# A change to a kernel

A Trainium2 kernel in raw Bass. Each change is traced through the code before it is run; then its result is given, and at the end why.

## The inputs

From the reference program:

~~~python
kernel_name = 'mk_macaron_d1_jaxref_r8_457fb9'
_drawn_inputs = setup_inputs
def setup_inputs(seed: int=0):
    np.random.seed(seed)
    _w = jnp.asarray
    def _L0_attn_setup():
        import jax, jax.numpy as jnp
        import numpy as np
        D_MODEL = 128
        NUM_HEADS = 16
        HEAD_DIM = D_MODEL // NUM_HEADS
        LN_EPS = 1e-05
        def _layernorm(x, gamma, beta):
            mu = jnp.mean(x, axis=-1, keepdims=True)
            var = jnp.mean(jnp.square(x - mu), axis=-1, keepdims=True)
            return (x - mu) * jax.lax.rsqrt(var + LN_EPS) * gamma + beta
        key = jax.random.key(seed)
        ks = jax.random.split(key, 7)
        B, S, D = (2, 256, D_MODEL)
        x = jax.random.normal(ks[0], (B, S, D), dtype=jnp.float32)
        lim1 = 1.0 / np.sqrt(D)
        W1 = jax.random.uniform(ks[1], (D, 4 * D), minval=-lim1, maxval=lim1, dtype=jnp.float32)
        b1 = jax.random.uniform(ks[2], (4 * D,), minval=-lim1, maxval=lim1, dtype=jnp.float32)
        W2 = jax.random.uniform(ks[3], (D, D), minval=-lim1, maxval=lim1, dtype=jnp.float32)
        b2 = jax.random.uniform(ks[4], (D,), minval=-lim1, maxval=lim1, dtype=jnp.float32)
        gamma = jnp.ones((D,), dtype=jnp.float32)
        beta = jnp.zeros((D,), dtype=jnp.float32)
        return {'x': x, 'W1': W1, 'b1': b1, 'W2': W2, 'b2': b2, 'gamma': gamma, 'beta': beta}
    _L0_attn_in = _L0_attn_setup()
    def _L0_ffn_setup():
        import jax, jax.numpy as jnp
        import numpy as np
        D_MODEL = 128
        D_FF = 512
        NUM_EXPERTS = 8
        TOP_K = 2
        B, S = (4, 512)
        key = jax.random.key(seed)
        ks = jax.random.split(key, 7)
        s_dm = 1.0 / np.sqrt(D_MODEL)
        s_ff = 1.0 / np.sqrt(D_FF)
        return {'x': jax.random.normal(ks[0], (B, S, D_MODEL), jnp.float32), 'router_w': jax.random.normal(ks[1], (D_MODEL, NUM_EXPERTS), jnp.float32) * s_dm, 'router_b': jnp.zeros((NUM_EXPERTS,), jnp.float32), 'w1': jax.random.normal(ks[2], (NUM_EXPERTS, D_MODEL, D_FF), jnp.float32) * s_dm, 'b1': jnp.zeros((NUM_EXPERTS, D_FF), jnp.float32), 'w2': jax.random.normal(ks[3], (NUM_EXPERTS, D_FF, D_MODEL), jnp.float32) * s_ff, 'b2': jnp.zeros((NUM_EXPERTS, D_MODEL), jnp.float32)}
    _L0_ffn_in = _L0_ffn_setup()
    _d = {'L0_attn_x': _L0_attn_in['x'], 'L0_attn_W1': _L0_attn_in['W1'], 'L0_attn_b1': _L0_attn_in['b1'], 'L0_attn_W2': _L0_attn_in['W2'], 'L0_attn_b2': _L0_attn_in['b2'], 'L0_attn_gamma': _L0_attn_in['gamma'], 'L0_attn_beta': _L0_attn_in['beta'], 'L0_ffn_router_w': _L0_ffn_in['router_w'], 'L0_ffn_router_b': _L0_ffn_in['router_b'], 'L0_ffn_w1': _L0_ffn_in['w1'], 'L0_ffn_b1': _L0_ffn_in['b1'], 'L0_ffn_w2': _L0_ffn_in['w2'], 'L0_ffn_b2': _L0_ffn_in['b2']}
    _x0 = _d['L0_attn_x']
    _d['L0_attn_x'] = jax.random.normal(jax.random.fold_in(jax.random.key(seed), 1), (8, 256, 128), dtype=_x0.dtype)
    del _x0
    return _d
def setup_inputs(seed=0):
    import zlib
    import numpy as np
    out = dict(_drawn_inputs(seed))
    spreads = {'L0_attn_gamma': (1.0, 0.2),
     'L0_attn_beta': (0.0, 0.1),
     'L0_ffn_router_b': (0.0, 0.1),
     'L0_ffn_b1': (0.0, 0.1),
     'L0_ffn_b2': (0.0, 0.1)}
    factors = {}
    for name, (base, spread) in spreads.items():
        noise = np.random.default_rng([zlib.crc32(name.encode()), seed]).standard_normal(out[name].shape)
        drawn = base * np.exp(spread * noise) if base else spread * noise
        out[name] = jnp.asarray(drawn.astype(out[name].dtype))
    for name, factor in factors.items():
        out[name] = (out[name] * factor).astype(out[name].dtype)
    return out
~~~

## The kernel

This version passes the check below. Parts that the changes do not touch are left out, as marked.

~~~python
from contextlib import ExitStack
import numpy as np
import concourse.bass as bass
from concourse import mybir
F32 = mybir.dt.float32
F32R = mybir.dt.float32r
F16 = mybir.dt.float16
BF16 = mybir.dt.bfloat16
I32 = mybir.dt.int32
U32 = mybir.dt.uint32
ALU = mybir.AluOpType
ACT = mybir.ActivationFunctionType
AX = mybir.AxisListType
P = 128
D = 128
BATCH, SEQ = 8, 256
TOKENS = BATCH * SEQ
TILES = TOKENS // P
TPB = SEQ // P
HEADS, HD = 16, 8
HG = 4
GROUPS = HEADS // HG
REP = 4
EXPERTS, FF = 8, 512
CHUNKS = FF // P
TOPK = 2
SLOT_TILES = 40
MAP_STEP = 8
RING = 4
AHEAD = 5
EPS = 1e-5
RSQRT_SEED = 0x5F3759DF
NEWTON = 3
C_W1, C_W2, C_B1, C_B2 = 0, FF, 2 * FF, 2 * FF + CHUNKS
RECORD = C_B2 + D
class Steps:
    def __init__(self, engine, semaphore):
        self.engine, self.semaphore, self.count, self.turn = engine, semaphore, 0, 0
    def mark(self, instruction):
        instruction.then_inc(self.semaphore, 1)
        self.count += 1
    def settle(self):
        self.engine.wait_ge(self.semaphore, self.turn + self.count)
    def done(self, instruction):
        self.mark(instruction)
        self.settle()
    def enter(self, i, per_turn):
        self.turn, self.start, self.per_turn = i * per_turn, self.count, per_turn
    def leave(self, turns):
        assert self.count - self.start == self.per_turn, (self.count - self.start, self.per_turn)
        self.count, self.turn = self.start + turns * self.per_turn, 0
def wait(engine, semaphore, value):
    if not isinstance(value, int) or value > 0:
        engine.wait_ge(semaphore, value)
def macaron(nc, x, W1, b1, W2, b2, gamma, beta, router_w, router_b, w1, fb1, w2, fb2, out):
    ctx = ExitStack()
    with ctx:
        def sb(name, shape, dt=F32):
            return ctx.enter_context(nc.sbuf_tensor(name, shape, dt))
        def sem(name):
            return ctx.enter_context(nc.semaphore(name))
        xn_rows = nc.dram_tensor("xn_rows", [TOKENS, D], F32).ap()
        y_rows = nc.dram_tensor("y_rows", [TOPK * TOKENS + SLOT_TILES * P, D], F32).ap()
        ident = sb("ident", [P, P])
        ones = sb("ones", [P, P])
        ones_h = sb("ones_h", [P, P], BF16)
        before = sb("before", [P, P], BF16)
# ... lines 68 to 87 left out
        spread = sb("spread", [P, 4, GROUPS, P], F32R)
        X = sb("X", [P, TILES, D])
# ... lines 90 to 94 left out
        LG = sb("LG", [P, TILES, EXPERTS])
# ... lines 96 to 116 left out
        YL = region[:].rearrange("p (t j d) -> p t j d", j=TOPK, d=D)
        A = region[:].rearrange("p (n j q) -> p n j q", j=HG, q=SEQ)
# ... lines 119 to 128 left out
        XG = sb("XG", [P, RING, D])
        XT = sb("XT", [P, RING, P])
        WB = sb("WB", [P, RING, RECORD])
        HT = sb("HT", [P, 2, CHUNKS, P])
        YG = sb("YG", [P, RING, D])
        XTr = HT[:].rearrange("p a c q -> p a (c q)")
        XA = sb("XA", [P, TPB, D])
        xt_hi = sb("xt_hi", [P, SEQ], F32R)
        xt_lo = sb("xt_lo", [P, SEQ], F32R)
        QK = sb("QK", [P, 2, SEQ])
        qk_hi = sb("qk_hi", [P, 2, SEQ], F32R)
        qk_lo = sb("qk_lo", [P, 2, SEQ], F32R)
        uv_pre = sb("uv_pre", [P, TPB, 2 * D])
        U = sb("U", [P, TILES, D])
        XN = U
        VP = sb("VP", [P, 2, TPB, D + 32])
        KS = sb("KS", [P, 2, GROUPS, SEQ], F32R)
        QS = sb("QS", [P, GROUPS, SEQ])
        QM = sb("QM", [P, 2, GROUPS, HG, SEQ], F32R)
        AT = sb("AT", [P, GROUPS, SEQ])
        Z = sb("Z", [P, TPB, D])
        YT = sb("YT", [P, TPB, P])
        zst = sb("zst", [P, TPB, 6])
        z_sum = sb("z_sum", [P, TPB])
        z_diff = sb("z_diff", [P, TPB])
        z_var = sb("z_var", [P, TPB])
# ... lines 155 to 157 left out
        Y = sb("Y", [P, TPB, D])
        PS = ctx.enter_context(nc.psum_tensor("PS", [P, 8, 512], F32))
        names = """made passed loaded router_in  bias_ps bias_out set_up spread_zero dve_own
            ln_x xn_ready x_t_ps x_t_out logits_ps tops_diff exp_top chosen_made counts_ps
            load_made map_ps src_staged xg_t_ps xt_ready w_staged up_ps gelu_out down_ps y_ready y_loaded
            dst_staged x_out x_final ln_ready xn_attn xa_ready x_biased xt_ps xt_split qk_ps qk_act uv_ps uv_biased uv_act qk_split rep_ps rep_out qm_ready
            s_ps s_act av_ps at_out z_ps z_gated z_centred yt_ps yt_out y_ps y_out stored stored_xn""".split()
        S = {n: sem(n) for n in names}
# ... lines 166 to 172 left out
        LOADS = 9
        MADE = 16
# ... lines 175 to 177 left out
        OWN_PER_PAIR = 2 * 17
        QTR = TILES // 4
# ... lines 180 to 199 left out
            def ffn(f):
                for c in range(4):
                    sp.wait_ge(S["xn_ready"], 4 * f + c + 1)
                    sp.dma_start(xn_rows[c * QTR * P:(c + 1) * QTR * P, :].rearrange("(t p) d -> p t d", p=P),
                                 XN[:, c * QTR:(c + 1) * QTR, :]).then_inc(S["stored_xn"], 16)
                for k in range(RING):
                    sp.wait_ge(scattered[k], 16 * (f + 1) * SLOT_TILES // RING)
                for c in range(4):
                    rows = y_rows[c * QTR * P * TOPK:(c + 1) * QTR * P * TOPK, :]
                    sp.dma_start(YL[:, c * QTR:(c + 1) * QTR, :, :],
                                 rows.rearrange("(t p j) d -> p t j d", p=P, j=TOPK)).then_inc(y_back[c], 16)
# ... lines 211 to 217 left out
        def _(pool):
            def make(ins):
                ins.then_inc(made, 1)
            make(pool.memset(ident[:], 0.0))
# ... lines 222 to 225 left out
            make(pool.memset(ones8[:], 1.0))
            make(pool.iota(iota[:], pattern=[[1, P]], base=0, channel_multiplier=0,
                           allow_small_or_imprecise_dtypes=True))
            make(pool.iota(token_id[:], pattern=[[P, TILES]], base=0, channel_multiplier=1,
                           allow_small_or_imprecise_dtypes=True))
            make(pool.iota(rank_of[:], pattern=[[-1, EXPERTS]], base=EXPERTS, channel_multiplier=0,
                           allow_small_or_imprecise_dtypes=True))
            make(pool.iota(spare_row[:], pattern=[[P, SLOT_TILES]], base=TOPK * TOKENS + 1, channel_multiplier=1,
                           allow_small_or_imprecise_dtypes=True))
            make(pool.memset(running[:, 0:1], 0.0))
            pool.wait_ge(made, 11)
            make(pool.affine_select(out=ident[:], in_=ident[:], compare_op=ALU.not_equal, fill=1.0, base=0,
                                    pattern=[[-1, P]], channel_multiplier=1))
            make(pool.affine_select(out=before[:], in_=before[:], compare_op=ALU.is_gt, fill=0.0, base=0,
                                    pattern=[[1, P]], channel_multiplier=-1))
            make(pool.memset(VP[:, :, :, D:D + 32], 0.0))
            make(pool.affine_select(out=quarter[:], in_=quarter[:], compare_op=ALU.is_ge, fill=0.0, base=0,
                                    pattern=[[-32, HG]], channel_multiplier=1))
            pool.wait_ge(made, MADE - 1)
            make(pool.affine_select(out=quarter[:], in_=quarter[:], compare_op=ALU.is_ge, fill=0.0, base=31,
                                    pattern=[[32, HG]], channel_multiplier=-1))
            pool.memset(spread[:].bitcast(F32), 0.0).then_inc(spread_zero, 1)
            pool.wait_ge(loaded, 16 * LOADS)
            pool.tensor_copy(beta_all[:], cols[:, 1:2].to_broadcast([P, P])).then_inc(set_up, 1)
            pool.tensor_scalar(w_out_g[:], w_out[:], cols[:, 0:1], 1.0, ALU.mult, ALU.mult).then_inc(set_up, 1)
            pool.tensor_copy(w_in_hi[:], w_in[:]).then_inc(set_up, 1)
            pool.wait_ge(set_up, 3)
            pool.tensor_tensor(w_in_lo[:], w_in[:], w_in_hi[:].bitcast(F32), ALU.subtract).then_inc(set_up, 1)
            pool.wait_ge(spread_zero, 1)
            pool.wait_ge(made, MADE)
            picks = ident[:].rearrange("p (h d) -> p h d", d=HD)
            for part, copies in enumerate(((0, 1), (2, 3), (0, 2), (1, 3))):
                to = spread[:, part, :, :].rearrange("p g (j r d) -> p (g j) r d", r=REP, d=HD)
                for r in copies:
                    last = pool.tensor_copy(to[:, :, r, :], picks)
            last.then_inc(set_up, 1)
            def ffn(f):
                n0, r0 = f * SLOT_TILES, f * (SLOT_TILES // RING)
                def gather(s, k):
                    pool.wait_ge(S["src_staged"], s + (n0 + 1))
                    pool.sem_inc(S["passed"], 1)
                    pool.indirect_dma_start(XG[:, k, :], None, xn_rows,
                                            bass.IndirectOffsetOnAxis(ap=src_s[k][:], axis=0)).then_inc(gathered[k], 16)
                def scatter(s, k):
                    pool.wait_ge(S["y_ready"], s + (n0 + 1))
                    pool.sem_inc(S["passed"], 1)
                    pool.indirect_dma_start(y_rows, bass.IndirectOffsetOnAxis(ap=dst_s[k][:], axis=0),
                                            YG[:, k, :], None).then_inc(scattered[k], 16)
                def group(g, is_last=False, before_last=False):
                    for k in range(RING):
                        if not is_last and not (before_last and k + AHEAD >= 2 * RING):
                            gather(g * RING + k + AHEAD, (k + AHEAD) % RING)
                        scatter(g * RING + k, k)
                pool.wait_ge(S["stored_xn"], 64 * (f + 1))
                for s in range(AHEAD):
                    gather(s, s % RING)
                group(0)
                with pool.Fori(1, SLOT_TILES // RING - 2) as g:
                    group(g)
                group(SLOT_TILES // RING - 2, before_last=True)
                group(SLOT_TILES // RING - 1, is_last=True)
            def masks(b, par):
                for r in range(2):
                    pool.wait_ge(S["rep_out"], b * 4 + (r + 1))
                    if r == 0:
                        wait(pool, S["s_ps"], (b - 1) * 8)
                    pool.sem_inc(S["passed"], 1)
                    for j in range(HG):
                        last = pool.tensor_scalar(QM[:, par, 2 * r:2 * r + 2, j, :], QS[:, 2 * r:2 * r + 2, :],
                                                  quarter[:, j:j + 1], 1.0, ALU.mult, ALU.mult)
                    last.then_inc(S["qm_ready"], 1)
            def prepare(b):
                wait(pool, S["xt_ps"], b)
                pool.sem_inc(S["passed"], 1)
                pool.tensor_copy(XA[:], XN[:, bass.ds(b * TPB, TPB), :]).then_inc(S["xa_ready"], 1)
            ffn(0)
            pool.wait_ge(S["xn_attn"], 1)
# ... lines 303 to 321 left out
        def _(pe):
            def keep_warm(n, bank=3):
                for _ in range(n):
                    pe.matmul(PS[:, bank, 0:P], ones[:], ones[:], start=True, stop=True)
# ... lines 326 to 342 left out
            def turn_rows(f, c):
                if f == 0:
                    pe.wait_ge(x_in[c], 16)
                else:
                    pe.wait_ge(S["x_final"], 1 if c < 3 else 2)
                wait(pe, S["x_t_out"], 4 * f + c - 1)
                for k in range(QTR):
                    mm = pe.transpose(PS[:, c % 2, k * P:(k + 1) * P], X[:, c * QTR + k, :], ident[:])
                mm.then_inc(S["x_t_ps"], 1)
            def router_products(f, c):
                pe.wait_ge(S["x_t_out"], 4 * f + c + 1)
                for k in range(QTR):
                    t = c * QTR + k
                    mm = pe.matmul(PS[:, 3, t * EXPERTS:(t + 1) * EXPERTS], XTr[:, c % 2, k * P:(k + 1) * P], rw[:],
                                   start=True, stop=True)
                mm.then_inc(S["logits_ps"], 1)
            def ffn(f):
                n0 = f * SLOT_TILES
# ... lines 361 to 375 left out
                for n in range(TOPK * TILES):
                    if n % MAP_STEP == 0:
                        pe.wait_ge(S["load_made"], (TOPK * TILES * f + n) // MAP_STEP + 1)
                    mm = pe.matmul(PS[:, 5, 0:2 * SLOT_TILES], in_tile[:, n, :],
                                   tile_load[:, n, :, :].rearrange("p a s -> p (a s)"),
                                   start=(n == 0), stop=(n == TOPK * TILES - 1))
                mm.then_inc(S["map_ps"], 1)
                keep_warm(12)
                if f == 0:
                    pe.wait_ge(bias_out, 5)
                def turn(s, k, g):
                    pe.wait_ge(gathered[k], (g + (f * SLOT_TILES // RING + 1)) * 16)
                    wait(pe, S["xt_ready"], s + (n0 - 1))
                    pe.transpose(PS[:, k % 2, 0:P], XG[:, k, :], ident[:]).then_inc(S["xg_t_ps"], 1)
                def up(s, k):
                    pe.wait_ge(S["xt_ready"], s + (n0 + 1))
                    pe.wait_ge(S["w_staged"], s + (n0 + 1))
                    wait(pe, S["gelu_out"], (s + (n0 - 1)) * CHUNKS)
                    for c in range(CHUNKS):
                        mm = pe.matmul(PS[:, 2 + k % 2, c * P:(c + 1) * P], WB[:, k, C_W1 + c:C_W1 + FF:CHUNKS],
                                       XT[:, k, :], start=True, stop=True)
                    mm.then_inc(S["up_ps"], 1)
                def down(s, k):
                    wait(pe, S["y_ready"], s + (n0 - 1))
                    for c in range(CHUNKS):
                        pe.wait_ge(S["gelu_out"], (s + n0) * CHUNKS + (c + 1))
                        mm = pe.matmul(PS[:, 4 + k % 2, 0:D], HT[:, k % 2, c, :],
                                       WB[:, k, C_W2 + c * D:C_W2 + (c + 1) * D],
                                       start=(c == 0), stop=(c == CHUNKS - 1))
                    mm.then_inc(S["down_ps"], 1)
                def group(g, is_last):
                    for k in range(RING):
# ... lines 408 to 419 left out
            def project(b, part):
                if part == "turn":
                    pe.wait_ge(S["xa_ready"], b + 1)
                    if isinstance(b, int) and b < 3:
                        wait(pe, S["rep_out"], 4 * (b - 1) + 3)
                    else:
                        pe.wait_ge(S["yt_out"], b - 2)
                    for t in range(TPB):
                        mm = pe.transpose(PS[:, 5, t * P:(t + 1) * P], XA[:, t, :], ident[:])
                    mm.then_inc(S["xt_ps"], 1)
                elif part == "qk":
                    pe.wait_ge(S["xt_split"], b + 1)
                    if isinstance(b, int) and b < 3:
                        wait(pe, S["rep_out"], 4 * b)
                    else:
                        pe.wait_ge(S["y_out"], b - 2)
                    for c in range(2):
                        q = slice((2 + c) * D, (3 + c) * D)
                        for n, (w, m) in enumerate(((w_in_hi, xt_hi), (w_in_hi, xt_lo), (w_in_lo, xt_hi))):
                            mm = pe.matmul(PS[:, 4, c * SEQ:(c + 1) * SEQ], w[:, q], m[:], start=(n == 0), stop=(n == 2))
                    mm.then_inc(S["qk_ps"], 1)
                else:
                    pe.wait_ge(S["rep_out"], b * 4 + 1)
                    wait(pe, S["z_gated"], b * 2 - 2)
                    for t in range(TPB):
                        q = slice(t * P, (t + 1) * P)
                        for n, (m, w) in enumerate(((xt_hi, w_in_hi), (xt_lo, w_in_hi), (xt_hi, w_in_lo))):
                            mm = pe.matmul(PS[:, 4, t * 2 * D:(t + 1) * 2 * D], m[:, q], w[:, 0:2 * D],
                                           start=(n == 0), stop=(n == 2))
                    mm.then_inc(S["uv_ps"], 1)
            def replicate(b, r):
                c, bank = r // 2, (4, 5, 5, 4)[r]
                if r == 0:
                    pe.wait_ge(S["qk_split"], b + 1)
                elif r == 1:
                    wait(pe, S["z_gated"], b * 2 - 3)
                elif r == 2:
                    pe.wait_ge(S["rep_out"], b * 4 + 2)
                else:
                    pe.wait_ge(S["uv_biased"], b + 1)
                for h in range(2):
                    g = 2 * (r % 2) + h
                    pe.matmul(PS[:, bank, h * SEQ:(h + 1) * SEQ], spread[:, 2 * c, g, :], qk_hi[:, c, :],
                              start=True, stop=False)
                    mm = pe.matmul(PS[:, bank, h * SEQ:(h + 1) * SEQ], spread[:, 2 * c + 1, g, :], qk_lo[:, c, :],
                                   start=False, stop=True)
                mm.then_inc(S["rep_ps"], 1)
            def scores(b, par, n):
                g, kt = n // 2, n % 2
                if n % 4 == 0:
                    pe.wait_ge(S["qm_ready"], b * 2 + (n // 4 + 1))
                    pe.wait_ge(S["rep_out"], b * 4 + (n // 4 + 3))
                wait(pe, S["s_act"], b * 8 + (n - 1))
                for h in range(2):
                    mm = pe.matmul(PS[:, 2 * (n % 2) + h, :], KS[:, par, g, kt * P:(kt + 1) * P],
                                   QM[:, par, g, 2 * h:2 * h + 2, :].rearrange("p j q -> p (j q)"),
                                   start=True, stop=True)
                mm.then_inc(S["s_ps"], 1)
            def attend(b, par, g):
                pe.wait_ge(S["uv_act"], b + 1)
                if g % 2 == 0:
                    wait(pe, S["at_out"], b * 2 + (g // 2 - 1))
                pe.wait_ge(S["s_act"], b * 8 + (2 * g + 2))
                for kt in range(TPB):
                    for j in range(HG):
                        h = (HG * g + j) * HD
                        mm = pe.matmul(PS[32 * j:32 * j + 32, 6 + g // 2, (g % 2) * SEQ:(g % 2 + 1) * SEQ],
                                       VP[:, par, kt, h:h + 32], A[:, (2 * g + kt) % 4, j, :],
                                       start=(kt == 0), stop=(kt == TPB - 1), tile_position=(0, 32 * j))
                mm.then_inc(S["av_ps"], 1)
            def back(b, t):
                if t == 0:
                    pe.wait_ge(S["at_out"], b * 2 + 2)
                if isinstance(b, int) and b >= BATCH - 2:
                    pe.wait_ge(S["y_out" if t else "yt_out"], b)
                elif t == 0:
                    pe.wait_ge(S["xt_split"], b + 3)
                else:
                    pe.wait_ge(S["rep_out"], b * 4 + 9)
                for g in range(GROUPS):
                    mm = pe.transpose(PS[:, 5 - t, g * P:(g + 1) * P], AT[:, g, t * P:(t + 1) * P], ident[:])
                mm.then_inc(S["z_ps"], 1)
            def output(b, part):
                if part == "turn":
                    pe.wait_ge(S["z_centred"], b + 1)
                    if not isinstance(b, int) or b < BATCH - 2:
                        pe.wait_ge(S["rep_out"], b * 4 + 11)
                    for t in range(TPB):
                        mm = pe.transpose(PS[:, 5, t * P:(t + 1) * P], Z[:, t, :], ident[:])
                    mm.then_inc(S["yt_ps"], 1)
                else:
                    pe.wait_ge(S["yt_out"], b + 1)
                    if not isinstance(b, int) or b < BATCH - 2:
                        pe.wait_ge(S["rep_out"], b * 4 + 12)
                    for t in range(TPB):
                        mm = pe.matmul(PS[:, 4, t * D:(t + 1) * D], YT[:, t, :], w_out_g[:], start=True, stop=True)
                    mm.then_inc(S["y_ps"], 1)
            def step(b, par, older=True, newer=2):
                scores(b, par, 0)
                scores(b, par, 1)
                if older:
                    attend(b - 1, 1 - par, 3)
                scores(b, par, 2)
                if newer:
                    replicate(b + 1, 0)
                attend(b, par, 0)
                if older:
                    back(b - 1, 0)
                scores(b, par, 3)
                if older:
                    back(b - 1, 1)
                if newer:
                    replicate(b + 1, 1)
                scores(b, par, 4)
                if newer:
                    project(b + 1, "uv")
                attend(b, par, 1)
                if newer:
                    replicate(b + 1, 2)
                scores(b, par, 5)
                if newer:
                    replicate(b + 1, 3)
                if older:
                    output(b - 1, "turn")
                scores(b, par, 6)
                if newer > 1:
                    project(b + 2, "turn")
                attend(b, par, 2)
                if older:
                    output(b - 1, "out")
                scores(b, par, 7)
                if newer > 1:
                    project(b + 2, "qk")
            def attention():
                pe.wait_ge(S["y_ready"], SLOT_TILES)
                pe.wait_ge(S["gelu_out"], SLOT_TILES * CHUNKS)
                pe.wait_ge(set_up, 5)
                pe.wait_ge(S["x_out"], 4)
                keep_warm(9)
                project(0, "turn")
                project(0, "qk")
                keep_warm(6)
                replicate(0, 0)
                replicate(0, 1)
                project(0, "uv")
                replicate(0, 2)
                replicate(0, 3)
                project(1, "turn")
                project(1, "qk")
                step(0, 0, older=False)
                step(1, 1)
                with pe.Fori(1, BATCH // 2 - 1) as i:
                    step(i * 2, 0)
                    step(i * 2 + 1, 1)
                step(BATCH - 2, 0, newer=1)
                step(BATCH - 1, 1, newer=0)
                b = BATCH - 1
                attend(b, 1, 3)
                pe.wait_ge(S["s_act"], 8 * BATCH)
                turn_rows(1, 0)
                back(b, 0)
                back(b, 1)
                turn_rows(1, 1)
                router_products(1, 0)
                turn_rows(1, 2)
                output(b, "turn")
                router_products(1, 1)
                output(b, "out")
                router_products(1, 2)
# ... lines 589 to 592 left out
        def _(act):
# ... lines 594 to 598 left out
            def ffn(f):
                n0 = f * SLOT_TILES
                for c in range(4):
                    act.wait_ge(S["x_t_ps"], 4 * f + c + 1)
                    wait(act, S["logits_ps"], 4 * f + c - 1)
                    act.copy(XTr[:, c % 2, :], PS[:, c % 2, :]).then_inc(S["x_t_out"], 1)
                def copy_biases():
                    for h in range(2):
                        act.wait_ge(bias_ps, h + 2)
                        act.copy(records[:, 4 * h:4 * h + 4, C_B2:RECORD],
                                 PS[:, h, :].rearrange("p (e d) -> p e d", d=D)).then_inc(bias_out, 1)
                    act.wait_ge(bias_ps, 4)
                    act.copy(uvb_all[:], PS[:, 2, 0:2 * D]).then_inc(bias_out, 1)
                    act.copy(yb_all[:], PS[:, 2, 2 * D:3 * D]).then_inc(bias_out, 1)
                act.wait_ge(S["ln_ready"], f + 1)
                for c in range(4):
                    for t in range(c * QTR, (c + 1) * QTR):
                        a = act.activation(XN[:, t, :], X[:, t, :], ACT.Identity, scale=rstd[:, t:t + 1],
                                           bias=shift[:, t:t + 1])
                    a.then_inc(S["xn_ready"], 1)
                act.wait_ge(S["tops_diff"], f + 1)
                act.activation(scr[1][:], scr[0][:], ACT.Exp).then_inc(S["exp_top"], 1)
                if f == 0:
                    copy_biases()
                def gelu(s, k):
                    wait(act, S["down_ps"], s + (n0 - 1))
                    act.wait_ge(S["up_ps"], s + (n0 + 1))
                    for c in range(CHUNKS):
                        act.activation(HT[:, k % 2, c, :], PS[:, 2 + k % 2, c * P:(c + 1) * P], ACT.Gelu,
                                       bias=WB[:, k, C_B1 + c:C_B1 + c + 1]).then_inc(S["gelu_out"], 1)
                for k in range(RING):
                    gelu(k, k)
                with act.Fori(1, SLOT_TILES // RING) as g:
                    for k in range(RING):
                        gelu(g * RING + k, k)
            def silu_scores(b, n):
                act.wait_ge(S["s_ps"], b * 8 + (n + 1))
                if n % 2 == 0:
                    wait(act, S["av_ps"], b * 4 + (n // 2 - 1))
                act.activation(A[:, n % 4, :, :].rearrange("p j q -> p (j q)"),
                               PS[:, 2 * (n % 2):2 * (n % 2) + 2, :].rearrange("p a q -> p (a q)"),
                               ACT.Silu).then_inc(S["s_act"], 1)
            def silu_qk(b):
                act.wait_ge(S["qk_ps"], b + 1)
                wait(act, S["qk_split"], b)
                for c in range(2):
                    a = act.activation(QK[:, c, :], PS[:, 4, c * SEQ:(c + 1) * SEQ], ACT.Silu, bias=cols[:, 4 + c:5 + c])
                a.then_inc(S["qk_act"], 1)
            def silu_uv(b, par):
                act.wait_ge(S["uv_biased"], b + 1)
                wait(act, S["av_ps"], (b - 1) * 4)
                act.activation(U[:, bass.ds(b * TPB, TPB), :], uv_pre[:, :, 0:D], ACT.Silu)
                act.activation(VP[:, par, :, 0:D], uv_pre[:, :, D:2 * D], ACT.Silu).then_inc(S["uv_act"], 1)
            def copy_keys(b, par, r):
                act.wait_ge(S["rep_ps"], b * 4 + (r + 1))
                wait(act, S["s_ps"], (b - 1) * 8)
                act.copy(KS[:, par, 2 * (r - 2):2 * (r - 1), :],
                         PS[:, 7 - r, :].rearrange("p (g q) -> p g q", g=2)).then_inc(S["rep_out"], 1)
            def step(b, par, newer=2):
                for n in range(5):
                    silu_scores(b, n)
                if newer:
                    copy_keys(b + 1, 1 - par, 2)
                silu_scores(b, 5)
                if newer:
                    copy_keys(b + 1, 1 - par, 3)
                silu_scores(b, 6)
                if newer:
                    silu_uv(b + 1, 1 - par)
                silu_scores(b, 7)
                if newer > 1:
                    silu_qk(b + 2)
# ... lines 671 to 685 left out
        def _(dve):
# ... lines 687 to 702 left out
            def tile_stats(t):
                return dve.bn_stats(stats[:, t, :], X[:, t, :])
            def coefficients():
                ln_coefficients(stats[:], mean[:], rstd[:], [w[:] for w in scr])
            def normalize_rows(first_t, end_t):
                for t in range(first_t, end_t):
                    n = dve.tensor_scalar(XN[:, t, :], X[:, t, :], mean[:, t:t + 1], rstd[:, t:t + 1],
                                          ALU.subtract, ALU.mult)
                n.then_inc(S["xn_attn"], 1)
            def ffn(f):
# ... lines 713 to 768 left out
                N = TOPK * TILES
# ... lines 770 to 800 left out
                def stage_src(s, k):
                    wait(dve, S["xg_t_ps"], s + (n0 - 3))
                    dve.tensor_copy(src_s[k][:], src_row[:, bass.ds(s, 1)]).then_inc(S["src_staged"], 1)
                def stage_weights(s, k):
                    wait(dve, S["y_ready"], s + (n0 - 3))
                    e = dve.value_load(tile_expert[0:1, bass.ds(s, 1)], min_val=0, max_val=EXPERTS - 1)
                    dve.tensor_copy(WB[:, k, :], records[:, bass.ds(e, 1), :].rearrange("p a r -> p (a r)")
                                    ).then_inc(S["w_staged"], 1)
                def evacuate_x(s, k):
                    dve.wait_ge(S["xg_t_ps"], s + (n0 + 1))
                    wait(dve, S["up_ps"], s + (n0 - 3))
                    dve.tensor_copy(XT[:, k, :], PS[:, k % 2, 0:P]).then_inc(S["xt_ready"], 1)
                def evacuate_y(s, k, g):
                    wait(dve, scattered[k], (g + f * (SLOT_TILES // RING)) * 16)
                    dve.tensor_copy(dst_s[k][:], dst_row[:, bass.ds(s, 1)]).then_inc(S["dst_staged"], 1)
                    dve.wait_ge(S["down_ps"], s + (n0 + 1))
                    dve.wait_ge(S["w_staged"], s + (n0 + 1))
                    dve.tensor_tensor(YG[:, k, :], PS[:, 4 + k % 2, 0:D], WB[:, k, C_B2:RECORD], ALU.add
                                      ).then_inc(S["y_ready"], 1)
# ... lines 820 to 866 left out
            def split_x(b):
                dve.wait_ge(S["xt_ps"], b + 1)
                wait(dve, S["uv_ps"], b)
                link(dve.tensor_copy(xt_hi[:], PS[:, 5, 0:SEQ]))
                dve.tensor_tensor(xt_lo[:], PS[:, 5, 0:SEQ], xt_hi[:].bitcast(F32), ALU.subtract).then_inc(S["xt_split"], 1)
            def split_qk_high(b):
                dve.wait_ge(S["qk_act"], b + 1)
                wait(dve, S["rep_ps"], b * 4)
                own.mark(dve.tensor_copy(qk_hi[:], QK[:]))
            def split_qk_low(b):
                own.settle()
                dve.tensor_tensor(qk_lo[:], QK[:], qk_hi[:].bitcast(F32), ALU.subtract).then_inc(S["qk_split"], 1)
            def bias_uv(b):
                dve.wait_ge(S["uv_ps"], b + 1)
                wait(dve, S["uv_act"], b)
                dve.tensor_tensor(uv_pre[:], PS[:, 4, :].rearrange("p (t d) -> p t d", t=TPB),
                                  uvb_all[:].unsqueeze(1).to_broadcast([P, TPB, 2 * D]), ALU.add).then_inc(S["uv_biased"], 1)
            def copy_queries(b, r):
                dve.wait_ge(S["rep_ps"], b * 4 + (r + 1))
                wait(dve, S["qm_ready"], b * 2 + (r - 1))
                dve.tensor_copy(QS[:, 2 * r:2 * r + 2, :], PS[:, 4 + r, :].rearrange("p (g q) -> p g q", g=2)
                                ).then_inc(S["rep_out"], 1)
            def copy_heads(b, h):
                dve.wait_ge(S["av_ps"], b * 4 + (2 * h + 2))
                wait(dve, S["z_ps"], b * 2)
                dve.tensor_copy(AT[:, 2 * h:2 * h + 2, :], PS[:, 6 + h, :].rearrange("p (g q) -> p g q", g=2)
                                ).then_inc(S["at_out"], 1)
            def gate(b, t):
                dve.wait_ge(S["z_ps"], b * 2 + (t + 1))
                if t == 0:
                    wait(dve, S["yt_ps"], b)
                heads = PS[:, 5 - t, :].rearrange("p (h r) -> p h r", r=32)[:, :, 0:HD]
                u = U[:, bass.ds(b * TPB + t, 1), :].rearrange("p a (h r) -> p (a h) r", r=HD)
                dve.scalar_tensor_tensor(out=Z[:, t, :].rearrange("p (h r) -> p h r", r=HD), in0=heads,
                                         scalar=0.5 / SEQ, in1=u, op0=ALU.mult, op1=ALU.mult).then_inc(S["z_gated"], 1)
            def z_stats(b):
                dve.wait_ge(S["z_gated"], b * 2 + 2)
                for t in range(TPB):
                    n = dve.bn_stats(zst[:, t, :], Z[:, t, :])
                own.mark(n)
            def z_sums():
                own.settle()
                dve.tensor_tensor(z_diff[:], zst[:, :, 1], zst[:, :, 4], ALU.subtract)
                dve.tensor_tensor(z_var[:], zst[:, :, 2], zst[:, :, 5], ALU.add)
                own.mark(dve.tensor_tensor(z_sum[:], zst[:, :, 1], zst[:, :, 4], ALU.add))
            def z_centre():
                own.settle()
                for t in range(TPB):
                    n = dve.tensor_scalar(Z[:, t, :], Z[:, t, :], 2.0, z_sum[:, t:t + 1], ALU.mult, ALU.subtract)
                n.then_inc(S["z_centred"], 1)
                dve.tensor_scalar(z_var[:], z_var[:], 4.0 / D, EPS, ALU.mult, ALU.add)
                own.mark(dve.tensor_tensor(z_diff[:], z_diff[:], z_diff[:], ALU.mult))
            def z_variance():
                own.settle()
                own.mark(dve.tensor_tensor(z_var[:], z_var[:], z_diff[:], ALU.add))
            def root_seed():
                own.settle()
                dve.tensor_scalar(z_half[:], z_var[:], -0.5, None, ALU.mult)
                own.mark(dve.tensor_scalar(z_rstd[:].bitcast(I32), z_var[:].bitcast(I32), -0.5, float(RSQRT_SEED),
                                           ALU.mult, ALU.add))
            def root_square():
                own.settle()
                own.mark(dve.tensor_tensor(z_step[:], z_rstd[:], z_rstd[:], ALU.mult))
            def root_scale():
                own.settle()
                own.mark(dve.tensor_tensor(z_step[:], z_step[:], z_half[:], ALU.mult))
            def root_refine():
                own.settle()
                own.mark(dve.scalar_tensor_tensor(out=z_rstd[:], in0=z_step[:], scalar=1.5, in1=z_rstd[:],
                                                  op0=ALU.add, op1=ALU.mult))
            def copy_yt(b):
                dve.wait_ge(S["yt_ps"], b + 1)
                wait(dve, S["y_ps"], b)
                dve.tensor_copy(YT[:], PS[:, 5, 0:SEQ].rearrange("p (t d) -> p t d", t=TPB)).then_inc(S["yt_out"], 1)
            def copy_y(b):
                dve.wait_ge(S["y_ps"], b + 1)
                dve.tensor_copy(Y[:], PS[:, 4, 0:TPB * D].rearrange("p (t d) -> p t d", t=TPB)).then_inc(S["y_out"], 1)
            def add_y(b):
                own.settle()
                dve.wait_ge(S["y_out"], b + 1)
                dve.wait_ge(S["x_biased"], 1)
                for t in range(TPB):
                    xt = X[:, bass.ds(b * TPB + t, 1), :].rearrange("p a d -> p (a d)")
                    n = dve.scalar_tensor_tensor(out=xt, in0=Y[:, t, :], scalar=z_rstd[:, t:t + 1], in1=xt,
                                                 op0=ALU.mult, op1=ALU.add)
                own.mark(n)
            def step(b, older=True, newer=2, root=True):
                if older:
                    copy_heads(b - 1, 1)
                if root:
                    root_square()
                if newer:
                    copy_queries(b + 1, 0)
                if root:
                    root_scale()
                if older:
                    gate(b - 1, 0)
                if root:
                    root_refine()
                if older:
                    gate(b - 1, 1)
                if root:
                    root_square()
                if older:
                    z_stats(b - 1)
                if newer:
                    copy_queries(b + 1, 1)
                if root:
                    root_scale()
                if older:
                    z_sums()
                if root:
                    root_refine()
                if root:
                    root_square()
                if newer:
                    bias_uv(b + 1)
                if older:
                    z_centre()
                if root:
                    root_scale()
                copy_heads(b, 0)
                if older:
                    z_variance()
                if root:
                    root_refine()
                if older:
                    copy_yt(b - 1)
                if newer > 1:
                    split_x(b + 2)
                if root:
                    add_y(b - 2)
                if older:
                    root_seed()
                    copy_y(b - 1)
                if newer > 1:
                    split_qk_high(b + 2)
                    split_qk_low(b + 2)
            def root():
                for _ in range(NEWTON):
                    root_square()
                    root_scale()
                    root_refine()
            def attention():
                split_x(0)
                normalize_rows(TPB, 4 * TPB)
                split_qk_high(0)
                split_qk_low(0)
                normalize_rows(4 * TPB, TILES)
                copy_queries(0, 0)
                copy_queries(0, 1)
                bias_uv(0)
                split_x(1)
                split_qk_high(1)
                split_qk_low(1)
                step(0, older=False, root=False)
                step(1, root=False)
                with dve.Fori(0, BATCH // 2 - 2) as i:
                    own.enter(i, OWN_PER_PAIR)
                    step(i * 2 + 2)
                    step(i * 2 + 3)
                own.leave(BATCH // 2 - 2)
                step(BATCH - 2, newer=1)
                step(BATCH - 1, newer=0)
                b = BATCH - 1
                own.settle()
                dve.sem_inc(S["x_final"], 1)
                copy_heads(b, 1)
                gate(b, 0)
                gate(b, 1)
                z_stats(b)
                z_sums()
                z_centre()
                z_variance()
                copy_yt(b)
                root()
                add_y(b - 1)
                root_seed()
                for n in range(NEWTON):
                    root_square()
                    tile_stats(4 * n)
                    root_scale()
                    tile_stats(4 * n + 1)
                    root_refine()
                    tile_stats(4 * n + 2)
                    tile_stats(4 * n + 3)
                copy_y(b)
                add_y(b)
                own.settle()
                dve.sem_inc(S["x_final"], 1)
                for t in range(TILES - 2 * TPB, TILES):
                    n = tile_stats(t)
                link(n)
# ... lines 1060 to 1063 left out
INPUTS = ["L0_attn_x", "L0_attn_W1", "L0_attn_b1", "L0_attn_W2", "L0_attn_b2", "L0_attn_gamma", "L0_attn_beta",
          "L0_ffn_router_w", "L0_ffn_router_b", "L0_ffn_w1", "L0_ffn_b1", "L0_ffn_w2", "L0_ffn_b2"]
def kernel(**inputs):
# ... lines 1067 to 1070 left out
    for name in INPUTS:
# ... lines 1072 to 1075 left out
        args.append(nc.dram_tensor(f"in_{name}", a.shape, mybir.dt.from_np(a.dtype), kind="ExternalInput").ap())
    args.append(nc.dram_tensor("out", (TOKENS, D), F32, kind="ExternalOutput").ap())
# ... lines 1078 to 1081 left out
~~~

## The check

Each version is built for the chip and then run in the instruction-level simulator with its race detector on. The run must end, and the outputs must be finite and agree with the reference within bounds. A version can fail by a data race, a semaphore race, a deadlock, NaN or inf, wrong values, a read of memory that it has not written, or a refusal by the build. The simulator fills memory that was never written with NaN and refuses most reads of bytes that still belong to an earlier tile.

## Change 1, to the kernel above

~~~diff
--- before.py
+++ after.py
@@ -28,6 +28,7 @@
 MAP_STEP = 8
 RING = 4
 AHEAD = 5
+V_STEP = HG * 32 + HD
 EPS = 1e-5
 RSQRT_SEED = 0x5F3759DF
 NEWTON = 3
@@ -141,11 +142,11 @@
         uv_pre = sb("uv_pre", [P, TPB, 2 * D])
         U = sb("U", [P, TILES, D])
         XN = U
-        VP = sb("VP", [P, 2, TPB, D + 32])
+        VP = sb("VP", [P, 2, TPB, GROUPS * V_STEP])
         KS = sb("KS", [P, 2, GROUPS, SEQ], F32R)
         QS = sb("QS", [P, GROUPS, SEQ])
         QM = sb("QM", [P, 2, GROUPS, HG, SEQ], F32R)
-        AT = sb("AT", [P, GROUPS, SEQ])
+        AT = sb("AT", [P, SEQ])
         Z = sb("Z", [P, TPB, D])
         YT = sb("YT", [P, TPB, P])
         zst = sb("zst", [P, TPB, 6])
@@ -238,7 +239,7 @@
                                     pattern=[[-1, P]], channel_multiplier=1))
             make(pool.affine_select(out=before[:], in_=before[:], compare_op=ALU.is_gt, fill=0.0, base=0,
                                     pattern=[[1, P]], channel_multiplier=-1))
-            make(pool.memset(VP[:, :, :, D:D + 32], 0.0))
+            make(pool.memset(VP[:], 0.0))
             make(pool.affine_select(out=quarter[:], in_=quarter[:], compare_op=ALU.is_ge, fill=0.0, base=0,
                                     pattern=[[-32, HG]], channel_multiplier=1))
             pool.wait_ge(made, MADE - 1)
@@ -253,11 +254,11 @@
             pool.tensor_tensor(w_in_lo[:], w_in[:], w_in_hi[:].bitcast(F32), ALU.subtract).then_inc(set_up, 1)
             pool.wait_ge(spread_zero, 1)
             pool.wait_ge(made, MADE)
-            picks = ident[:].rearrange("p (h d) -> p h d", d=HD)
+            picks = ident[:].rearrange("p (j g d) -> p g j d", g=GROUPS, d=HD)
             for part, copies in enumerate(((0, 1), (2, 3), (0, 2), (1, 3))):
-                to = spread[:, part, :, :].rearrange("p g (j r d) -> p (g j) r d", r=REP, d=HD)
+                to = spread[:, part, :, :].rearrange("p g (j r d) -> p g j r d", r=REP, d=HD)
                 for r in copies:
-                    last = pool.tensor_copy(to[:, :, r, :], picks)
+                    last = pool.tensor_copy(to[:, :, :, r, :], picks)
             last.then_inc(set_up, 1)
             def ffn(f):
                 n0, r0 = f * SLOT_TILES, f * (SLOT_TILES // RING)
@@ -440,7 +441,6 @@
                     mm.then_inc(S["qk_ps"], 1)
                 else:
                     pe.wait_ge(S["rep_out"], b * 4 + 1)
-                    wait(pe, S["z_gated"], b * 2 - 2)
                     for t in range(TPB):
                         q = slice(t * P, (t + 1) * P)
                         for n, (m, w) in enumerate(((xt_hi, w_in_hi), (xt_lo, w_in_hi), (xt_hi, w_in_lo))):
@@ -451,11 +451,9 @@
                 c, bank = r // 2, (4, 5, 5, 4)[r]
                 if r == 0:
                     pe.wait_ge(S["qk_split"], b + 1)
-                elif r == 1:
-                    wait(pe, S["z_gated"], b * 2 - 3)
                 elif r == 2:
                     pe.wait_ge(S["rep_out"], b * 4 + 2)
-                else:
+                elif r == 3:
                     pe.wait_ge(S["uv_biased"], b + 1)
                 for h in range(2):
                     g = 2 * (r % 2) + h
@@ -476,34 +474,31 @@
                                    start=True, stop=True)
                 mm.then_inc(S["s_ps"], 1)
             def attend(b, par, g):
-                pe.wait_ge(S["uv_act"], b + 1)
-                if g % 2 == 0:
-                    wait(pe, S["at_out"], b * 2 + (g // 2 - 1))
+                if g == 0:
+                    pe.wait_ge(S["uv_act"], b + 1)
+                    wait(pe, S["at_out"], b)
                 pe.wait_ge(S["s_act"], b * 8 + (2 * g + 2))
                 for kt in range(TPB):
                     for j in range(HG):
-                        h = (HG * g + j) * HD
-                        mm = pe.matmul(PS[32 * j:32 * j + 32, 6 + g // 2, (g % 2) * SEQ:(g % 2 + 1) * SEQ],
+                        h = (HG * g + j) * 32
+                        mm = pe.matmul(PS[32 * j:32 * j + 32, 6, 0:SEQ],
                                        VP[:, par, kt, h:h + 32], A[:, (2 * g + kt) % 4, j, :],
-                                       start=(kt == 0), stop=(kt == TPB - 1), tile_position=(0, 32 * j))
+                                       start=(g == 0 and kt == 0), stop=(g == GROUPS - 1 and kt == TPB - 1),
+                                       tile_position=(0, 32 * j))
                 mm.then_inc(S["av_ps"], 1)
-            def back(b, t):
-                if t == 0:
-                    pe.wait_ge(S["at_out"], b * 2 + 2)
-                if isinstance(b, int) and b >= BATCH - 2:
-                    pe.wait_ge(S["y_out" if t else "yt_out"], b)
-                elif t == 0:
-                    pe.wait_ge(S["xt_split"], b + 3)
-                else:
-                    pe.wait_ge(S["rep_out"], b * 4 + 9)
-                for g in range(GROUPS):
-                    mm = pe.transpose(PS[:, 5 - t, g * P:(g + 1) * P], AT[:, g, t * P:(t + 1) * P], ident[:])
+            def back(b):
+                pe.wait_ge(S["at_out"], b + 1)
+                wait(pe, S["z_gated"], b)
+                for t in range(TPB):
+                    mm = pe.transpose(PS[:, 7, t * P:(t + 1) * P], AT[:, t * P:(t + 1) * P], ident[:])
                 mm.then_inc(S["z_ps"], 1)
             def output(b, part):
                 if part == "turn":
                     pe.wait_ge(S["z_centred"], b + 1)
                     if not isinstance(b, int) or b < BATCH - 2:
                         pe.wait_ge(S["rep_out"], b * 4 + 11)
+                    else:
+                        pe.wait_ge(S["yt_out"], b)
                     for t in range(TPB):
                         mm = pe.transpose(PS[:, 5, t * P:(t + 1) * P], Z[:, t, :], ident[:])
                     mm.then_inc(S["yt_ps"], 1)
@@ -511,6 +506,8 @@
                     pe.wait_ge(S["yt_out"], b + 1)
                     if not isinstance(b, int) or b < BATCH - 2:
                         pe.wait_ge(S["rep_out"], b * 4 + 12)
+                    else:
+                        pe.wait_ge(S["y_out"], b)
                     for t in range(TPB):
                         mm = pe.matmul(PS[:, 4, t * D:(t + 1) * D], YT[:, t, :], w_out_g[:], start=True, stop=True)
                     mm.then_inc(S["y_ps"], 1)
@@ -524,10 +521,8 @@
                     replicate(b + 1, 0)
                 attend(b, par, 0)
                 if older:
-                    back(b - 1, 0)
+                    back(b - 1)
                 scores(b, par, 3)
-                if older:
-                    back(b - 1, 1)
                 if newer:
                     replicate(b + 1, 1)
                 scores(b, par, 4)
@@ -577,8 +572,7 @@
                 attend(b, 1, 3)
                 pe.wait_ge(S["s_act"], 8 * BATCH)
                 turn_rows(1, 0)
-                back(b, 0)
-                back(b, 1)
+                back(b)
                 turn_rows(1, 1)
                 router_products(1, 0)
                 turn_rows(1, 2)
@@ -648,7 +642,11 @@
                 act.wait_ge(S["uv_biased"], b + 1)
                 wait(act, S["av_ps"], (b - 1) * 4)
                 act.activation(U[:, bass.ds(b * TPB, TPB), :], uv_pre[:, :, 0:D], ACT.Silu)
-                act.activation(VP[:, par, :, 0:D], uv_pre[:, :, D:2 * D], ACT.Silu).then_inc(S["uv_act"], 1)
+                for t in range(TPB):
+                    to = VP[:, par, t, :].rearrange("p (g s) -> p g s", s=V_STEP)[:, :, 0:HG * 32]
+                    a = act.activation(to.rearrange("p g (j r) -> p g j r", r=32)[:, :, :, 0:HD],
+                                       uv_pre[:, t, D:2 * D].rearrange("p (j g r) -> p g j r", j=HG, r=HD), ACT.Silu)
+                a.then_inc(S["uv_act"], 1)
             def copy_keys(b, par, r):
                 act.wait_ge(S["rep_ps"], b * 4 + (r + 1))
                 wait(act, S["s_ps"], (b - 1) * 8)
@@ -886,21 +884,18 @@
                 wait(dve, S["qm_ready"], b * 2 + (r - 1))
                 dve.tensor_copy(QS[:, 2 * r:2 * r + 2, :], PS[:, 4 + r, :].rearrange("p (g q) -> p g q", g=2)
                                 ).then_inc(S["rep_out"], 1)
-            def copy_heads(b, h):
-                dve.wait_ge(S["av_ps"], b * 4 + (2 * h + 2))
-                wait(dve, S["z_ps"], b * 2)
-                dve.tensor_copy(AT[:, 2 * h:2 * h + 2, :], PS[:, 6 + h, :].rearrange("p (g q) -> p g q", g=2)
-                                ).then_inc(S["at_out"], 1)
-            def gate(b, t):
-                dve.wait_ge(S["z_ps"], b * 2 + (t + 1))
-                if t == 0:
-                    wait(dve, S["yt_ps"], b)
-                heads = PS[:, 5 - t, :].rearrange("p (h r) -> p h r", r=32)[:, :, 0:HD]
-                u = U[:, bass.ds(b * TPB + t, 1), :].rearrange("p a (h r) -> p (a h) r", r=HD)
-                dve.scalar_tensor_tensor(out=Z[:, t, :].rearrange("p (h r) -> p h r", r=HD), in0=heads,
-                                         scalar=0.5 / SEQ, in1=u, op0=ALU.mult, op1=ALU.mult).then_inc(S["z_gated"], 1)
+            def copy_heads(b):
+                dve.wait_ge(S["av_ps"], b * 4 + 4)
+                wait(dve, S["z_ps"], b)
+                dve.tensor_copy(AT[:], PS[:, 6, 0:SEQ]).then_inc(S["at_out"], 1)
+            def gate(b):
+                dve.wait_ge(S["z_ps"], b + 1)
+                wait(dve, S["yt_ps"], b)
+                dve.scalar_tensor_tensor(out=Z[:], in0=PS[:, 7, 0:TPB * D].rearrange("p (t d) -> p t d", t=TPB),
+                                         scalar=0.5 / SEQ, in1=U[:, bass.ds(b * TPB, TPB), :],
+                                         op0=ALU.mult, op1=ALU.mult).then_inc(S["z_gated"], 1)
             def z_stats(b):
-                dve.wait_ge(S["z_gated"], b * 2 + 2)
+                dve.wait_ge(S["z_gated"], b + 1)
                 for t in range(TPB):
                     n = dve.bn_stats(zst[:, t, :], Z[:, t, :])
                 own.mark(n)
@@ -952,7 +947,7 @@
                 own.mark(n)
             def step(b, older=True, newer=2, root=True):
                 if older:
-                    copy_heads(b - 1, 1)
+                    copy_heads(b - 1)
                 if root:
                     root_square()
                 if newer:
@@ -960,11 +955,9 @@
                 if root:
                     root_scale()
                 if older:
-                    gate(b - 1, 0)
+                    gate(b - 1)
                 if root:
                     root_refine()
-                if older:
-                    gate(b - 1, 1)
                 if root:
                     root_square()
                 if older:
@@ -985,7 +978,6 @@
                     z_centre()
                 if root:
                     root_scale()
-                copy_heads(b, 0)
                 if older:
                     z_variance()
                 if root:
@@ -1031,9 +1023,8 @@
                 b = BATCH - 1
                 own.settle()
                 dve.sem_inc(S["x_final"], 1)
-                copy_heads(b, 1)
-                gate(b, 0)
-                gate(b, 1)
+                copy_heads(b)
+                gate(b)
                 z_stats(b)
                 z_sums()
                 z_centre()
~~~

### Trace

1. The diff, in order.
   - `V_STEP` = 4*32+8 = 136.
   - `VP` grows from 160 to 4*136 = 544 columns per (par, t); `AT` shrinks to [P, 256].
   - The Pool memset now covers all of `VP`.
   - `picks` and `to` for `spread` are reordered by group and strip.
   - `project` "uv" and `replicate` r == 1 lose their `z_gated` waits.
   - `attend` writes bank 6 only and accumulates over all four groups; `uv_act` and `at_out` are waited on at g == 0 only.
   - `back` becomes one call into bank 7, waiting on `at_out` and `z_gated`.
   - `output` gains `yt_out` / `y_out` waits for the last batches.
   - `step` and `attention` call the merged `back`, `copy_heads` and `gate`.
   - `silu_uv` writes V with one activation per t, through strided views.
   - `copy_heads`, `gate` and `z_stats` use one count per batch.

2. The windows in `VP`. `to` places element (g, j, r) at g*136 + j*32 + r. `attend` reads 32 columns from (4g+j)*32 = g*128 + j*32, so the values of slot (g, j) sit at offset 8g..8g+7 in its window.
   - g=0, j=0: window 0..31, values 0..7.
   - g=1, j=2: window 192..223, values 200..207.
   - g=3, j=3: window 480..511, values 504..511.
   
   Windows do not overlap, and each value run stays in its own window (offset at most 31). The remaining columns are zero from `pool.memset(VP[:], 0.0)`. The product lands on output partition 32j+8g+r and adds zero elsewhere, so summing over g packs 128 partitions.

3. Could the full memset overwrite V written by ScalarE? The memset increments `made`; Pool runs `wait_ge(made, MADE)` before the `spread` copies, whose last one brings `set_up` to 5. `attention` on PE waits `set_up` 5 before its first projection, and `uv_ps` → `uv_biased` → ScalarE follows. Ordered.

4. Accumulation flags. `start=(g == 0 and kt == 0)` is issued once per j, on partitions 32j..32j+31. The Trainium skill's PSUM page states that the first matmul of a group clears the written bits of the bank in the quadrants it writes; strip j is exactly one quadrant, so the four starts do not disturb each other. Groups 1 to 3 use start False and add. No printed PE write reaches bank 6 between g=0 and g=3 of one batch: scores use 0 to 3, projections 4 and 5, `back` 7. For the next batch, g == 0 waits `at_out` ≥ b, that is, after batch b-1 was copied.

5. Banks 4 and 5 with the `z_gated` waits gone. Those waits guarded the old `back` outputs, which now go to bank 7.
   - uv(b+1) on bank 4 still waits `rep_out` 4(b+1)+1, the read of replicate 0.
   - replicate(b+1, 1) on bank 5 follows the xt of b+1; its read by `split_x` precedes `qk_split` b+2, waited for at r == 0.
   - output(6, "turn") waits `yt_out` 6 and output(7, "turn") waits `yt_out` 7, so earlier bank 5 contents have been copied; bank 4 uses `y_out` 6 and 7 in the same way.
   - Bank 7: back(0) waits nothing for `z_gated`; back(3) waits 3, back(7) waits 7, which is the reader of the previous contents.

6. Could the single counts deadlock? Trip b=1: PE runs attend(0,3), bringing `av_ps` to 4; DVE copy_heads(0) waits 4 and `z_ps` 0, and raises `at_out` to 1; attend(1,0) waits 1 and proceeds; back(0) waits 1 and raises `z_ps` to 1; gate(0) waits 1. Before gate, DVE runs copy_queries(2,0), whose replicate(2,0) precedes back(0) on PE and needs `qk_split` 3 from DVE's previous step. Middle b=4: `av_ps` 16, `at_out` 4, `z_ps` 4, `z_gated` 4. End: attend(7,3) gives 32, copy_heads(7) gives `at_out` 8, back(7) waits 8 and `z_gated` 7. No cycle appears. `own.mark` calls are unchanged, so `OWN_PER_PAIR` stands.

7. `gate`: in0 is PSUM bank 7 as [P,2,128], in1 is `U` in SBUF, out is `Z`; only one tensor input comes from PSUM, as the Trainium skill's PSUM page requires. Its read is natural: Z channel = AT partition = 32j+8g+r, multiplied by U channel 32j+8g+r. The slot (g, j) must therefore carry head 4j+g.

8. Scores per slot. `picks = ident[:].rearrange("p (j g d) -> p g j d", ...)` and `to` ordered "p g j r d" give `spread` group g, strip j the channels 32j+8g+d: head 4j+g. `copies` only choose r. Masks with `quarter[:, j]` select strip j, so the A values of (g, j) are scores of head 4j+g, consistent with step 7.

9. Does V carry the same head per slot? In `silu_uv` the destination is `to.rearrange("p g (j r) -> p g j r", r=32)[:, :, :, 0:HD]`: dims (g, j, r). The source is `uv_pre[:, t, D:2 * D].rearrange("p (j g r) -> p j g r", j=HG, r=HD)`: dims (j, g, r), with no transposition to g j. Since `HG` and `GROUPS` are both 4, both sides are [128, 4, 4, 8] and no shape mismatch shows. The copy pairs position by position: destination (a, b, r) receives channel 32a+8b+r.
   - slot g=0, j=0: head 0, wanted 0.
   - slot g=0, j=1: columns 32..39 receive channels 8..15, head 1; wanted 4*1+0 = head 4.
   - slot g=1, j=2: columns 200..207 receive channels 48..55, head 6; wanted head 9.
   - slot g=3, j=3: head 15, wanted 15.
   
   Slot (g, j) therefore holds V of head 4g+j while its scores come from head 4j+g; only the four diagonal slots agree.

10. Does something undo that exchange? V columns of `uv_pre` come from `w_in` columns in `project` and the `uvb_all` bias, and no hunk reorders them. The old code read V at (4g+j)*8 against scores from natural-order `picks`, so the columns were natural before and still are. The output side is natural by step 7, and `w_out_g` is untouched. Twelve of sixteen heads combine one head's scores with another's V.

11. Size of the error: `z_stats` and the centring normalize Z per token, so the small 0.5/SEQ factor does not hide it; `w_out_g` then mixes the wrong channels into `X`, and the second `ffn` routes on that `X`. Every value remains finite.

12. Other places. `VP` grows by 2*2*384*4 = 6144 bytes per partition, `AT` falls by 3072; the total cannot be formed from the printed lines and the growth is small. The new activation operands have one partition dim and three free dims, both in SBUF. The two activations per batch share one increment on the last; ScalarE's queue is strict FIFO, and `uv_act` is raised by the last. VP[par] reuse still waits `av_ps` (b-1)*4. Parts of `ffn` are left out and do not bear on the finding.

13. Weighing: orderings, banks and counts close on the printed waits. The mismatch in step 9 holds on every schedule and raises no error by itself, so the run should end with finite but wrong outputs.

Verdict before the run: it gives wrong values (chance of passing: 3 in 100).

### Result

The version passed the check.

## Why change 1 passed

A near version was refused by the build:

~~~text
AssertionError: scalar_tensor_tensor: in0 lowers to [[4096, 128], [8, 4], [32, 4], [1, 8]], which has 3 free dimensions of more than one element; the compiler back end takes at most two besides the partition dimension (contiguous dimensions merge: slice or rearrange the operand so that they do, or issue one scalar_tensor_tensor per outer index) (the compiler back end: "ScalarTensorTensor instruction requires 2D or 3D inputs")
  line 1058, in _: attention()
  line 1019, in attention: step(1, root=False)
  line 960, in step: gate(b - 1, 0)
  line 897, in gate: dve.scalar_tensor_tensor(out=Z[:, t, :].rearrange("p (g j r) -> p g j r", j=HG, r=HD), in0=heads,
~~~

From that version to this one (the hunks that bear on the fault; 4 others are left out):

~~~diff
--- before.py
+++ after.py
@@ -255,9 +255,9 @@
             pool.wait_ge(spread_zero, 1)
             pool.wait_ge(made, MADE)
-            picks = ident[:].rearrange("p (h d) -> p h d", d=HD)
+            picks = ident[:].rearrange("p (j g d) -> p g j d", g=GROUPS, d=HD)
             for part, copies in enumerate(((0, 1), (2, 3), (0, 2), (1, 3))):
-                to = spread[:, part, :, :].rearrange("p g (j r d) -> p (g j) r d", r=REP, d=HD)
+                to = spread[:, part, :, :].rearrange("p g (j r d) -> p g j r d", r=REP, d=HD)
                 for r in copies:
-                    last = pool.tensor_copy(to[:, :, r, :], picks)
+                    last = pool.tensor_copy(to[:, :, :, r, :], picks)
             last.then_inc(set_up, 1)
             def ffn(f):
@@ -646,5 +646,5 @@
                     to = VP[:, par, t, :].rearrange("p (g s) -> p g s", s=V_STEP)[:, :, 0:HG * 32]
                     a = act.activation(to.rearrange("p g (j r) -> p g j r", r=32)[:, :, :, 0:HD],
-                                       uv_pre[:, t, D:2 * D].rearrange("p (g j r) -> p g j r", j=HG, r=HD), ACT.Silu)
+                                       uv_pre[:, t, D:2 * D].rearrange("p (j g r) -> p g j r", j=HG, r=HD), ACT.Silu)
                 a.then_inc(S["uv_act"], 1)
             def copy_keys(b, par, r):
@@ -889,14 +889,12 @@
                 wait(dve, S["z_ps"], b)
                 dve.tensor_copy(AT[:], PS[:, 6, 0:SEQ]).then_inc(S["at_out"], 1)
-            def gate(b, t):
+            def gate(b):
                 dve.wait_ge(S["z_ps"], b + 1)
-                if t == 0:
-                    wait(dve, S["yt_ps"], b)
-                heads = PS[:, 7, t * P:(t + 1) * P].rearrange("p (j g r) -> p g j r", g=GROUPS, r=HD)
-                u = U[:, bass.ds(b * TPB + t, 1), :].rearrange("p a (g j r) -> p (a g) j r", j=HG, r=HD)
-                dve.scalar_tensor_tensor(out=Z[:, t, :].rearrange("p (g j r) -> p g j r", j=HG, r=HD), in0=heads,
-                                         scalar=0.5 / SEQ, in1=u, op0=ALU.mult, op1=ALU.mult).then_inc(S["z_gated"], 1)
+                wait(dve, S["yt_ps"], b)
+                dve.scalar_tensor_tensor(out=Z[:], in0=PS[:, 7, 0:TPB * D].rearrange("p (t d) -> p t d", t=TPB),
+                                         scalar=0.5 / SEQ, in1=U[:, bass.ds(b * TPB, TPB), :],
+                                         op0=ALU.mult, op1=ALU.mult).then_inc(S["z_gated"], 1)
             def z_stats(b):
-                dve.wait_ge(S["z_gated"], b * 2 + 2)
+                dve.wait_ge(S["z_gated"], b + 1)
                 for t in range(TPB):
                     n = dve.bn_stats(zst[:, t, :], Z[:, t, :])
~~~

The likeliest place to break is head order. `spread` now takes group g, strip j from `picks = ident[:].rearrange("p (j g d) -> p g j d", ...)`, that is channels 32j+8g+d, head 4j+g. V must agree, and the printed source does: `rearrange("p (j g r) -> p g j r", j=HG, r=HD)` gives slot (g, j) channels 32j+8g+r, again head 4j+g. `V_STEP` puts them at columns 136g+32j, so the window at 128g+32j holds them at 8g..8g+7. Summed over g, row 32j+8g+r of bank 6 carries channel 32j+8g+r.

`gate` can therefore read bank 7 in natural order: `in0=PS[:, 7, 0:TPB * D]` has two free dimensions that lie end to end, and so do `Z[:]` and the `U` slice.

The near version left `picks` and V natural, with head 4g+j on rows 32j+8g, and undid the exchange inside `gate` through `"p (j g r) -> p g j r"`. That operand is the message's [8, 4], [32, 4], [1, 8]: three free dimensions. The deciding rule comes from the message: `scalar_tensor_tensor` takes at most two besides the partition dimension. Moving the permutation into `picks` and `silu_uv` removes it from `gate`.

On a chip. No chip run of this version is shown, and a pass in the simulator leaves that open.

The trace in hindsight. Step 9 went wrong. It quotes the V source as `"p (j g r) -> p j g r"`, but the change prints `"p (j g r) -> p g j r"`. The claim of "no transposition" rests on that misquotation. With the printed pattern, slot g=0, j=1 receives channels 32..39, head 4, and g=1, j=2 receives channels 72..79, head 9, exactly what step 9 wanted. The conclusions of steps 10, 11 and 13 build on the error and fall with it: nothing needed undoing, and no head met another's V. Step 10's remarks that the V columns are natural and `w_out_g` untouched, and step 13's that orderings, banks and counts close, stand.

Step 7 rightly checked the channel order of `gate` and that only one of its tensor inputs comes from PSUM. It wrote in0 as [P,2,128] but did not hold the free dimensions each operand lowers to against a limit, the one that refused the near version. The shapes were printed: two groups of 128 adjacent elements in `PS[:, 7, 0:TPB * D]`. Steps 2, 4 and 8 hold on recount.

To carry over. When a change reorders heads, copy each rearrange pattern exactly from the code and carry one off-diagonal slot through scores, V and gate. Where the permutation sits in a `scalar_tensor_tensor` operand, count the free dimensions left after merging.
